# A change to a kernel

A Trainium2 kernel in raw Bass. Each change is traced through the code before it is run; then its result is given, and at the end why.

## The inputs

From the reference program:

~~~python
kernel_name = 'mk_conv_attn_hybrid_d2_conv_nchw256_r4_ddac19'
~~~

The reference program's inputs, by name, type and shape:

~~~text
x: float32 [4, 64, 56, 56]
L0_conv_w1c: float32 [32, 64]
L0_conv_b1c: float32 [32]
L0_conv_w2c: float32 [32, 64]
L0_conv_b2c: float32 [32]
L0_conv_w3c: float32 [64, 64]
L0_conv_b3c: float32 [64]
L0_conv_bn1_g: float32 [32]
L0_conv_bn1_b: float32 [32]
L0_conv_bn1_m: float32 [32]
L0_conv_bn1_v: float32 [32]
L0_conv_cw1: float32 [32, 32]
L0_conv_bn2_g: float32 [32]
L0_conv_bn2_b: float32 [32]
L0_conv_bn2_m: float32 [32]
L0_conv_bn2_v: float32 [32]
L0_conv_cw2: float32 [8, 32]
L0_conv_cw2_b: float32 [8]
L1_attn_att_w: float32 [192]
L1_attn_z_w: float32 [64, 128]
L1_attn_z_b: float32 [64]
L1_attn_r_w: float32 [64, 128]
L1_attn_r_b: float32 [64]
L1_attn_f_w: float32 [64, 128]
L1_attn_f_b: float32 [64]
L1_ffn_Wg: float32 [64, 8]
L1_ffn_bg: float32 [8]
L1_ffn_W1: float32 [8, 64, 256]
L1_ffn_b1: float32 [8, 256]
L1_ffn_W2: float32 [8, 256, 64]
L1_ffn_b2: float32 [8, 64]
~~~

## The kernel

This version passes the check below. Parts that the changes do not touch are left out, as marked.

~~~python
from contextlib import ExitStack
import numpy as np
import concourse.bass as bass
from concourse import mybir
F32 = mybir.dt.float32
F16 = mybir.dt.float16
ALU = mybir.AluOpType
ACT = mybir.ActivationFunctionType
AX = mybir.AxisListType
B, C, H, W = 4, 64, 56, 56
PIX = H * W
PAIRS = B // 2
K, PAD = 7, 3
# ... lines 14 to 20 left out
STEPS = 2 * K
# ... lines 22 to 163 left out
                act.wait_ge(bn_ready, 1)
                x2v = x2p[:, :].rearrange("p (r c) -> p r c", c=WP)
                for k in range(NCH):
                    act.wait_ge(conv_done, k + 1)
                    ps = psx[:, k % 2, :, 0:CH]
                    rows = slice(PAD + k * ROWS, PAD + (k + 1) * ROWS)
                    act.activation(x1[:, k * CH:(k + 1) * CH], ps[:, 0, :], ACT.Identity,
                                   bias=tmp[:, 2:3], scale=tmp[:, 0:1]).then_inc(evac_done, 1)
                    act.activation(x2v[:, rows, PAD:PAD + W], ps[:, 1, :].rearrange("p (r c) -> p r c", c=W),
                                   ACT.Identity, bias=tmp[:, 3:4], scale=tmp[:, 0:1]).then_inc(evac_done, 1)
                    for s in range(2):
                        x3v = x3st[:, s, 0:PADDED].rearrange("p (r c) -> p r c", c=WP)
                        act.activation(x3v[:, rows, PAD:PAD + W],
                                       ps[:, 2 + s, :].rearrange("p (r c) -> p r c", c=W), ACT.Identity,
                                       bias=vec("b3b" if s else "b3a")).then_inc(evac_done, 1)
            @block.tensor
            def _(pe):
                pe.wait_ge(c_in, 16)
                pe.wait_ge(bn_ready, 1)
                pe.transpose(psx[:, 1, 0, 0:128], cwt[:, :], mat("ident")).then_inc(cw_turned, 1)
                pe.wait_ge(moments, 1)
                pe.matmul(psx[:, 0, 0, 0:4], mat("pair_mean"), mom[:, :, :].rearrange("p t m -> p (t m)"),
                          start=True, stop=True).then_inc(grouped, 1)
                for k in range(NCH):
                    if k == 1:
                        pe.wait_ge(cw_copied, 1)
                    if k >= 2:
                        pe.wait_ge(evac_done, 4 * (k - 1))
                    for o, name, i in ((0, "w1", 0), (1, "w2", 0), (2, "w3", 0), (3, "w3", PAIRS)):
                        for t in range(PAIRS):
                            if k == 0 and o == 0:
                                pe.wait_ge(xn_ready, t + 1)
                            part = slice(64 * t, 64 * t + 64)
                            ins = pe.matmul(psx[part, k % 2, o, 0:CH], mat(name, i + t)[:, part],
                                            xn[:, t, k * CH:(k + 1) * CH], start=True, stop=True,
                                            tile_position=(0, 64 * t))
                    ins.then_inc(conv_done, 1)
def conv_main(nc, x, cst, front, win, x3_dram, x3_sent, conv_out, tres_in, last_in):
    with ExitStack() as ctx:
        def sb(name, shape, dt=F32):
            return ctx.enter_context(nc.sbuf_tensor(name, shape, dt))
        def psum(name, shape):
            return ctx.enter_context(nc.psum_tensor(name, shape, F32))
        def sem(name):
            return ctx.enter_context(nc.semaphore(name))
        diff = sb("cm_diff", [128, 2, NQ, CH])
        hid = sb("cm_hid", [128, 2, 2, 2, CH])
        lg = sb("cm_lg", [128, 2, STEPS, CH])
        prod = sb("cm_prod", [128, 2, NQ, CH])
        top = sb("cm_top", [128, CH])
        topb = sb("cm_topb", [128, CH])
        tq = sb("cm_tq", [32, 3, CH])
        dsum = sb("cm_dsum", [128, CH])
        rden = sb("cm_rden", [128, CH])
        cout = sb("cm_cout", [128, 2, CH])
        ps_hid = psum("cm_ps_hid", [128, 2, 2, BANK])
        ps_lg = psum("cm_ps_lg", [128, BANK])
        ps_acc = psum("cm_ps_acc", [128, 2, BANK])
        ps_den = psum("cm_ps_den", [128, BANK])
        sub_done = sem("cm_sub_done")
        relu_done = sem("cm_relu_done")
        hid_done = sem("cm_hid_done")
        hrelu_done = sem("cm_hrelu_done")
        logit_done = sem("cm_logit_done")
        logit_out = sem("cm_logit_out")
        run_done = sem("cm_run_done")
        top_done = sem("cm_top_done")
        shift_done = sem("cm_shift_done")
        exp_done = sem("cm_exp_done")
        win_in = [sem(f"cm_win_in{a}") for a in range(2)]
        prod_done = sem("cm_prod_done")
        acc_done = sem("cm_acc_done")
        acc_out = sem("cm_acc_out")
        den_done = sem("cm_den_done")
        den_out = sem("cm_den_out")
        rden_done = sem("cm_rden_done")
        out_done = sem("cm_out_done")
        out_sent = sem("cm_out_sent")
        out_free = sem("cm_out_free")
        lanes_done = sem("cm_lanes_done")
# ... lines 244 to 250 stand in the diff
            return cst[:, a:a + n]
        def vec(name):
            a = CONV_COLS["vec"][0] + VEC[name]
            return cst[:, a:a + 1]
        def schedule(eng, body):
            body(0, 0, 0)
            body(1, 1, 1)
            with eng.Fori(0, (NCH - 3) // 2) as it:
                body(it * 2 + 2, 0, None)
                body(it * 2 + 3, 1, None)
            body(NCH - 1, (NCH - 1) % 2, NCH - 1)
            body(NCH, NCH % 2, NCH)
            body(NCH + 1, (NCH + 1) % 2, NCH + 1)
        tres, xa = tokens_of_front(front), second_window(win)
        def stage(i, par, known, j, d):
            back, k = divmod(j - d, STEPS)
            if known is not None and not 0 <= known + back < NCH:
                return None
            return i + back, (par + back) % 2, k
        with nc.Block() as block:
            @block.sync
            def _(sp):
                sp.sem_inc(out_free, 1)
                sp.wait_ge(x3_sent, 64)
                def body(i, par, known):
                    if known is None or known < NCH:
                        if known is None or known >= 2:
                            sp.wait_ge(prod_done, (i - 1) * HALVES)
                        for q in range(NQ):
                            src = bass.AP(tensor=x3_dram.tensor, offset=q + i * (ROWS * WP),
                                          ap=[[SP * STAGE, B * NH], [STAGE, SP], [1, WIN]])
                            sp.dma_start(win[32 * q:32 * q + 32, par, :, :], src).then_inc(win_in[par], 16)
                    if known is None or known >= 2:
                        c = i - 2
                        sp.wait_ge(out_done, c + 1)
                        for r in range(4):
                            dst = bass.AP(tensor=conv_out.tensor, offset=r * PIX + c * CH,
                                          ap=[[C * PIX, B], [SP * PIX, NH], [4 * PIX, 2], [1, CH]])
                            sp.dma_start(dst, cout[32 * r:32 * r + 32, :, :]).then_inc(out_sent, 16)
                        sp.wait_ge(out_sent, (c + 1) * 64)
                        sp.sem_inc(out_free, 1)
                    if known == NCH:
                        sp.wait_ge(sub_done, NCH * STEPS)
                        sp.wait_ge(prod_done, (NCH - 1) * HALVES)
                        for t in range(PAIRS):
                            fetch(t, slice(0, PIX - CH), tres_in[t])
                            sp.dma_start(xa[:, t, :], x[2 * t:2 * t + 2].rearrange("b c h w -> (b c) (h w)")) \
                                .then_inc(tres_in[t], 16)
                def fetch(t, cut, arrived):
                    sp.dma_start(tres[:, t, cut], conv_out[2 * t:2 * t + 2].rearrange("b c n -> (b c) n")[:, cut]) \
                        .then_inc(arrived, 16)
                schedule(sp, body)
                for t in range(PAIRS):
                    fetch(t, slice(PIX - CH, PIX), last_in[t])
            @block.gpsimd
            def _(pool):
                for a in range(2):
                    pool.memset(lg[96:128, a, 1::2, :], 0.0).then_inc(lanes_done, 1)
            @block.vector
            def _(v):
                def sub(i, par, j, early):
                    dy, x0, n = taps(j)
                    if not early:
                        v.wait_ge(hid_done, i * HALVES + 2 * (j - 1))
                    a = bass.AP(tensor=front, offset=i * CH, ap=[[PIX + PADDED, 128], [0, n], [1, CH]])
                    b = bass.AP(tensor=front, offset=i * (ROWS * WP) + PIX + dy * WP + x0,
                                ap=[[PIX + PADDED, 128], [1, n], [WP, ROWS], [1, W]])
                    v.tensor_tensor(diff[:, j % 2, 0:n, :].rearrange("p n (r c) -> p n r c", c=W),
                                    a.rearrange("p n (r c) -> p n r c", c=W), b, ALU.subtract).then_inc(sub_done, 1)
                def running(c, par, k):
                    n = 32 * taps(k)[2]
                    v.wait_ge(logit_out, c * STEPS + k + 1)
                    if k == 0:
                        v.tensor_copy(top[:, :], lg[:, par, k, :]).then_inc(run_done, 1)
                    else:
                        v.wait_ge(run_done, c * STEPS + k)
                        v.tensor_tensor(top[0:n, :], top[0:n, :], lg[0:n, par, k, :], ALU.max).then_inc(run_done, 1)
                def across(c):
                    v.wait_ge(gathered, c + 1)
                    v.tensor_tensor(tq[:, 0, :], top[0:32, :], tq[:, 0, :], ALU.max).then_inc(top_done, 1)
                    v.tensor_tensor(tq[:, 1, :], tq[:, 1, :], tq[:, 2, :], ALU.max).then_inc(top_done, 1)
                    v.wait_ge(top_done, c * TOPS + 2)
                    v.tensor_tensor(tq[:, 0, :], tq[:, 0, :], tq[:, 1, :], ALU.max).then_inc(top_done, 1)
                def shift(c, par, k):
                    n = 32 * taps(k)[2]
                    if k == 0:
                        v.wait_ge(topb_done, c + 1)
                    v.tensor_tensor(lg[0:n, par, k, :], lg[0:n, par, k, :], topb[0:n, :],
                                    ALU.subtract).then_inc(shift_done, 1)
                def product(c, par, k, known_c):
                    dy, x0, n = taps(k)
                    if known_c == 0 and k == 0:
                        v.wait_ge(lanes_done, 2)
                    if k == 0:
                        v.wait_ge(win_in[par], window_count(c, par, known_c))
                    v.wait_ge(exp_done, c * STEPS + k + 1)
                    for hs in range(2):
                        if not (known_c == 0 and k == 0):
                            v.wait_ge(acc_done, c * HALVES + 2 * k + hs - 1)
                        wv = win[:, par, 4 * hs:4 * hs + 4, dy * WP:(dy + ROWS) * WP] \
                            .rearrange("p s (r c) -> p s r c", c=WP)[:, :, :, x0:x0 + W]
                        ev = lg[:, par, k, :].unsqueeze(1).broadcast_to([128, 4, CH])
                        v.tensor_tensor(prod[:, hs, :, :].rearrange("p s (r c) -> p s r c", c=W), wv,
                                        ev.rearrange("p s (r c) -> p s r c", c=W), ALU.mult).then_inc(prod_done, 1)
                def window_count(c, par, known_c):
                    return 64 * (c // 2 + 1) if known_c is not None else (c - par) * 32 + 64
                def output(c):
                    v.wait_ge(den_out, c + 1)
                    v.reciprocal(rden[:, :], rden[:, :]).then_inc(rden_done, 1)
                    v.wait_ge(rden_done, c + 1)
                    v.tensor_tensor(cout[:, :, :], cout[:, :, :], rden[:, :].unsqueeze(1).broadcast_to([128, 2, CH]),
                                    ALU.mult).then_inc(out_done, 1)
                def body(i, par, known):
                    for j in range(STEPS):
                        at = stage(i, par, known, j, -1)
                        if at:
                            sub(*at, early=(known == 0 and at[2] < 2 and j < 2))
                        at = stage(i, par, known, j, STEPS + SHIFT_D)
                        if at:
                            shift(*at)
                        at = stage(i, par, known, j, 2)
                        if at:
                            running(*at)
                        back = stage(i, par, known, j, STEPS + SUM_D)
                        if back:
# ... lines 376 to 382 stand in the diff
            @block.scalar
            def _(act):
                def front(i, par, j):
                    n = taps(j)[2]
                    act.wait_ge(sub_done, i * STEPS + j + 1)
                    act.activation(diff[:, j % 2, 0:n, :], diff[:, j % 2, 0:n, :], ACT.Relu).then_inc(relu_done, 1)
                def hidden(i, par, j, known):
                    n = taps(j)[2]
                    for a in range(2):
                        m = min(2, n - 2 * a)
                        act.wait_ge(hid_done, i * HALVES + 2 * j + a + 1)
                        if not (known == 0 and j < 2):
                            act.wait_ge(logit_done, i * STEPS + j - 1)
                        act.activation(hid[:, j % 2, a, 0:m, :], ps_hid[:, a, 0:m, 0:CH], ACT.Relu,
                                       bias=vec("t2")).then_inc(hrelu_done, 1)
                def exponent(c, par, k):
                    n = 32 * taps(k)[2]
                    act.wait_ge(shift_done, c * STEPS + k + 1)
                    act.activation(lg[0:n, par, k, :], lg[0:n, par, k, :], ACT.Exp).then_inc(exp_done, 1)
                def logits(c, par, k, known_c):
                    n = 32 * taps(k)[2]
                    act.wait_ge(logit_done, c * STEPS + k + 1)
                    if known_c is None or known_c >= 2:
                        act.wait_ge(acc_done, (c - 2) * HALVES + 2 * k + 2)
                    act.activation(lg[0:n, par, k, :], ps_lg[0:n, 0:CH], ACT.Identity,
                                   bias=vec("cw2b")[0:n]).then_inc(logit_out, 1)
                def gather(c):
                    act.wait_ge(run_done, (c + 1) * STEPS)
                    for q in range(1, NQ):
                        ins = act.copy(tq[:, q - 1, :], top[32 * q:32 * q + 32, :])
                    ins.then_inc(gathered, 1)
                def scatter(c):
                    act.wait_ge(top_done, (c + 1) * TOPS)
                    for q in range(NQ):
                        ins = act.copy(topb[32 * q:32 * q + 32, :], tq[:, 0, :])
                    ins.then_inc(topb_done, 1)
                def body(i, par, known):
                    for j in range(STEPS):
                        at = stage(i, par, known, j, -1)
                        if at:
                            front(*at)
                        at = stage(i, par, known, j, 0)
                        if at:
                            hidden(*at, known)
                        at = stage(i, par, known, j, 3)
                        if at and j == 2:
                            scatter(at[0])
                        if j == SUM_D + 1 and (known is None or known >= 2):
                            act.wait_ge(den_done, i - 1)
                            act.copy(rden[:, :], ps_lg[:, 0:CH]).then_inc(den_out, 1)
                        at = stage(i, par, known, j, STEPS + EXP_D)
                        if at:
                            exponent(*at)
                        at = stage(i, par, known, j, 1)
                        if at:
                            logits(*at, known_c=at[0] if known is not None else None)
                        at = stage(i, par, known, j, 2)
                        if at and j == 1:
                            gather(at[0])
                        if j == SUM_D - 1 and (known is None or known >= 2):
                            act.wait_ge(acc_done, (i - 1) * HALVES)
                            act.wait_ge(out_free, i - 1)
                            act.copy(dsum[:, :], ps_den[:, 0:CH])
                            act.copy(cout[:, :, :], ps_acc[:, :, 0:CH]).then_inc(acc_out, 1)
                front(0, 0, 0)
                schedule(act, body)
            @block.tensor
            def _(pe):
                def hidden(i, par, j, known):
                    n = taps(j)[2]
                    pe.wait_ge(relu_done, i * STEPS + j + 1)
                    for a in range(2):
                        m = min(2, n - 2 * a)
                        if not (known == 0 and j == 0):
                            pe.wait_ge(hrelu_done, i * HALVES + 2 * j + a - 1)
                        for b in range(m):
                            ins = pe.matmul(ps_hid[:, a, b, 0:CH], mat("cw1"), diff[:, j % 2, 2 * a + b, :],
                                            start=True, stop=True)
                        ins.then_inc(hid_done, 1)
                def logits(c, par, k, known_c, den_chunk):
                    if not (known_c == 0 and k == 0):
                        pe.wait_ge(logit_out, c * STEPS + k)
                    if den_chunk is not None:
                        pe.wait_ge(acc_out, den_chunk + 1)
                        pe.matmul(ps_lg[:, 0:CH], mat("tap_sum_all"), dsum[:, :], start=True,
                                  stop=True).then_inc(den_done, 1)
                        pe.wait_ge(den_out, den_chunk + 1)
                    n = taps(k)[2]
                    for q in range(n):
                        if q % 2 == 0:
                            pe.wait_ge(hrelu_done, c * HALVES + 2 * k + q // 2 + 1)
                        ins = pe.matmul(ps_lg[32 * q:32 * q + 32, 0:CH], mat("cw2", 32), hid[:, k % 2, q // 2, q % 2, :],
                                        start=True, stop=True, tile_position=(0, 32 * q))
                    ins.then_inc(logit_done, 1)
                def sums(c, par, k, known_c):
                    if k == 0 and known_c == 0:
                        pe.wait_ge(lanes_done, 2)
                    if k == 0 and known_c != 0:
                        pe.wait_ge(acc_out, c)
                    r = k % NQ
                    pe.wait_ge(exp_done, c * STEPS + k + 1)
                    pe.matmul(ps_den[32 * r:32 * r + 32, 0:CH], mat("tap_sum", 32), lg[:, par, k, :],
                              start=(k < NQ), stop=(k >= STEPS - NQ), tile_position=(0, 32 * r))
                    for hs in range(2):
                        pe.wait_ge(prod_done, c * HALVES + 2 * k + hs + 1)
                        for r in range(4):
                            ins = pe.matmul(ps_acc[32 * r:32 * r + 32, hs, 0:CH], mat("tap_sum", 32),
                                            prod[:, hs, r, :], start=(k == 0), stop=(k == STEPS - 1),
                                            tile_position=(0, 32 * r))
                        ins.then_inc(acc_done, 1)
                def body(i, par, known):
                    for j in range(STEPS):
                        at = stage(i, par, known, j, 0)
                        if at:
                            hidden(*at, known)
                        den = i - 2 if j == SUM_D + 1 and (known is None or known >= 2) else None
                        at = stage(i, par, known, j, 1)
                        if at:
                            logits(*at, known_c=at[0] if known is not None else None, den_chunk=den)
                        elif den is not None:
# ... lines 503 to 505 left out
                        at = stage(i, par, known, j, STEPS + SUM_D)
                        if at:
                            sums(*at, known_c=at[0] if known is not None else None)
# ... lines 509 to 530 left out
def columns_of(k):
    return slice(k * CH, (k + 1) * CH) if isinstance(k, int) else bass.ds(k * CH, CH)
def column_of(k):
    return slice(k, k + 1) if isinstance(k, int) else bass.ds(k, 1)
# ... lines 535 to 538 left out
def attention(nc, tok, tres, xa, xhat, xT, xs, vh, vl, wa, attn, tres_in, last_in, t1_dram, in_t):
    with ExitStack() as ctx:
# ... lines 541 to 626 left out
        def before(b, q, n):
            return (b - 1, NCH + q - n) if isinstance(q, int) and q < n else (b, q - n)
        def first_bank(k):
            return ps_s[:, k % 4 // 2, k % 2, 0:CH]
        with nc.Block() as block:
# ... lines 632 to 666 left out
            def _(pe):
# ... lines 668 to 686 left out
                def rough_scores(b, q, i, par, e):
# ... lines 688 to 690 left out
                    elif e == 0 and not (b == 0 and isinstance(q, int) and q == 0):
# ... lines 692 to 695 left out
                    queries = slice(start, start + NORM) if isinstance(q, int) else bass.ds(start, NORM)
                    pe.matmul(ps_m[0:NORM, (e + par) % 2, 0:CH], vh[:, b, queries], xs[:, b, kb * CH:(kb + 1) * CH],
                              start=True, stop=True).then_inc(rough_done, 1)
                def scores(m, k, n, par, s, a):
                    if a == 0 and s < SL - 1 and not (isinstance(n, int) and n == 0 and s < 2):
# ... lines 701 to 708 left out
                def sums(m, n, par, s, a):
                    if a == 0:
                        if s == 0 and not (isinstance(n, int) and n == 0):
# ... lines 712 to 742 left out
                def body(b, q, i, par):
                    step = (b, q) if isinstance(q, int) else None
# ... lines 745 to 783 left out
            def _(act):
# ... lines 785 to 788 left out
                def body(b, q, i, par):
                    step = (b, q) if isinstance(q, int) else None
# ... lines 791 to 845 left out
            def _(v):
# ... lines 847 to 923 left out
                def divide(m, k, n, par):
                    v.wait_ge(den_done, n + 1)
                    if not (isinstance(n, int) and n == 0):
# ... lines 927 to 932 left out
                def body(b, q, i, par):
                    step = (b, q) if isinstance(q, int) else None
# ... lines 935 to 962 left out
def gates_and_experts(nc, tok, ffn_c, wa, xhat, xT, attn, tres, in_t, t1_dram, out):
    with ExitStack() as ctx:
# ... lines 965 to 968 left out
        R = NT * 2
# ... lines 970 to 1063 left out
        with nc.Block() as block:
# ... lines 1065 to 1082 left out
            def _(pe):
# ... lines 1084 to 1169 left out
                def body(b, k, u, before):
                    def hidden(j):
                        n = order(j // HP2)[j % HP2][0]
                        behind = len(hidden_banks(b))
                        if b == 1 and isinstance(k, int) and j < 4:
# ... lines 1175 to 1187 left out
                    if b % 2 == 0 and isinstance(k, int) and k == 0:
                        pe.wait_ge(stacked[b // 2], 64)
                    if b < 2 and isinstance(k, int) and k == 0:
# ... lines 1191 to 1608 left out
~~~

## The check

Each version is built for the chip and then run in the instruction-level simulator with its race detector on. The run must end, and the outputs must be finite and agree with the reference within bounds. A version can fail by a data race, a semaphore race, a deadlock, NaN or inf, wrong values, a read of memory that it has not written, or a refusal by the build. The simulator fills memory that was never written with NaN and refuses most reads of bytes that still belong to an earlier tile.

## Change 1, to the kernel above

~~~diff
--- before.py
+++ after.py
@@ -244,7 +244,7 @@
         gathered = sem("cm_gathered")
         topb_done = sem("cm_topb_done")
         TOPS = 3
-        SHIFT_D, EXP_D, SUM_D = 2, 3, 4
+        SHIFT_D, EXP_D, SUM_D = 3, 4, 5
         HALVES = 2 * STEPS
         def mat(name, n=128):
             a = CONV_COLS[name][0]
@@ -376,7 +376,7 @@
                             product(*back, known_c=back[0] if known is not None else None)
                         if at and j == 1:
                             across(at[0])
-                        if j == 6 and (known is None or known >= 2):
+                        if j == SUM_D + 2 and (known is None or known >= 2):
                             output(i - 2)
                 sub(0, 0, 0, True)
                 schedule(v, body)
~~~

### Trace

1. The diff, in order. Hunk one: `SHIFT_D, EXP_D, SUM_D` go from 2, 3, 4 to 3, 4, 5. This delays by one step the shift (`lg`, `topb`, `shift_done`), the exponent (`exp_done`), the product and the sums (`prod`, `ps_acc`, `ps_den`), and the evacuation at `j == SUM_D - 1` and the denominator at `j == SUM_D + 1`. Hunk two: `output(i - 2)` moves from j == 6 to `j == SUM_D + 2` = 7. No shape, tile or semaphore is added.

2. Constants: K = 7, so STEPS = 14, HALVES = 28, TOPS = 3. `stage` uses `divmod(j - d, STEPS)`. With d = 19 the product and sums of chunk i-2, k=13, fall at trip i, j=4 (4-19 = -15 gives back -2, k 13). Chunk i-1, k=0, falls at j=5.

3. Is the evacuation still between two chunks? ScalarE at j=4 waits `acc_done` (i-1)*28, which is met by PE's sums at j=4 of the same trip. PE at j=5 begins chunk i-1 with `pe.wait_ge(acc_out, c)`, c = i-1; the evacuation of chunk i-2 brings acc_out to i-1. This holds, in trip 2 (counts 28 and 1) as in the last trip, NCH+1.

4. Denominator: at j=6 PE waits `acc_out` i-1, writes `ps_lg` and increments den_done. ScalarE at j=6 waits den_done i-1 and copies to `rden` before its own logits call. VectorE at j=7 waits den_out i-1. Both sides moved together, so no cycle appears here. PE's leading wait, `logit_out`, is met by ScalarE's logits at j=5, which precede that point.

5. Does slot reuse in `lg` survive? Logits of chunk c, k, run at step 14c+k+1 and wait `acc_done` (c-2)*28+2k+2. The sums for that now sit at 14(c-2)+k+19 = 14c+k-9, still ten steps earlier. That acc_done follows prod_done, so the readers of `lg` are covered by the wait. The window reload waits `prod_done` (i-1)*28, a count that is independent of the distances.

6. Start of the shift: scatter of chunk i-1 is on ScalarE at j=2 (d=3, j-3 = -1, k=13). `shift` with k=0 is on VectorE at j=3 and waits `topb_done` c+1. The read after write is closed by that wait.

7. Now the end of the shift against the next scatter, since `topb` is a single buffer. Chunk c, k=13, is shifted at d = 17: j-17 = -15 gives j=2 of trip c+2. Before the change it was j=1, where `shift(*at)` precedes `across(at[0])` in the body.
Take c=0. VectorE in trip 2: j=1 has sub, shift(0,12), running(1,13), then `across(1)`, whose third op brings top_done to 6. Then j=2 has sub(2,3), and only then shift(0,13), reading `topb[0:n, :]`.
ScalarE in trip 2, j=2: front(2,3), hidden(2,2), then scatter(1), which waits `top_done` 6 and copies into all of `topb`.

8. Does anything else hold scatter(1) behind shift(0,13)? The candidates:
- `top_done` 6 comes from across(1), which VectorE issues before shift(0,13).
- front(2,3) waits `sub_done` 32, given by sub(2,3), also issued ahead of that shift.
- hidden(2,2) waits `hid_done` up to 62 from PE, whose input is relu_done 31 from front(2,2).
- The latest exponent ScalarE has passed is at j=1, d=18: k=11, `shift_done` 12. Exponent(0,12) stands after the scatter in the body, and exponent(0,13), the one needing shift_done 14, is at j=3.
None follows shift(0,13). In the other direction, `shift` waits `topb_done` only at k=0, so k=13 is not held either. Would the values at least be safe? No: the overwritten maximum belongs to chunk 1, while k=13 of chunk 0 still needs chunk 0's.

9. How wide is the overlap? `n = 32 * taps(k)[2]`; the body of `taps` is left out, but n is at least one 32-partition group, and scatter writes all four, so the bytes meet. The engines run in parallel and synchronise only through semaphores, as the Trainium skill's big-picture page states. A read on VectorE and a write on ScalarE of `topb` are therefore unordered. The pair recurs every trip from 2 on.

10. Remaining places: `output` waits out_done through the usual counts, and `out_free` i-1 is raised by SP after the previous store. The last body, NCH+1, contains j=4 and j=7, so nothing drops off the end. No deadlock shows.

11. Weighing: the write-after-read on `topb` is unordered on every schedule, and the race detector meets it in trip 2, before any output comparison. Wrong maxima in the softmax would be a later symptom. The forecast is a data race between scatter(c+1) and shift(c,13).

Verdict before the run: it fails with a data race (chance of passing: 4 in 100).

### Result

The version failed with a data race.

~~~text
RaceCondition: Single-core race (core 0)
WRITE(cm_topb) without proper synchronization with prior op READ(cm_topb) which is DVE instruction #165, but this WRITE is only synchronized with DVE instructions through #164.
Prior Instruction I-745 : DVE TensorTensor out=[dt.float32@cm_lg_set+5824:[[12544, 96], [1, 448]]] in=[dt.float32@cm_lg_set+5824:[[12544, 96], [1, 448]], dt.float32@cm_topb_set:[[448, 96], [1, 448]]] op=AluOpType.subtract  update:S[cm_shift_done]++1
Current Instruction I-2150 : ACT TensorCopy wait:S[cm_top_done]>=R[Activation_tmp_2147] out=[dt.float32@cm_topb_set:[[448, 32], [1, 448]]] in=[dt.float32@cm_tq_set:[[1344, 32], [1, 448]]] 
~~~

## Trying a fix

Steps 7 and 8 found this. DVE #165 is shift(0, 13), reading 96 partitions of `topb`; the ACT write is scatter(1)'s first copy, synchronized only through #164. Before the copies, scatter(c) needs `shift_done` at c * STEPS, covering chunk c-1's last read while keeping the new distances.

~~~diff
--- before.py
+++ after.py
@@ -414,4 +414,6 @@
                 def scatter(c):
                     act.wait_ge(top_done, (c + 1) * TOPS)
+                    if not (isinstance(c, int) and c == 0):
+                        act.wait_ge(shift_done, c * STEPS)
                     for q in range(NQ):
                         ins = act.copy(topb[32 * q:32 * q + 32, :], tq[:, 0, :])
~~~

For scatter(1) the count is 14, reached exactly by shift(0, 13), so all four copies follow the last read. The new risk is a cycle: that shift needs only sub(2, 3) and across(1) ahead of it, whose inputs ScalarE and PE supply before the scatter. The next chunk's shifts wait on `topb_done`, so the count cannot run past. The last scatter, in trip NCH, is served likewise. A hidden fault of the other moved stages remains possible, but their counts agree. Chance of passing: 91 in 100.

The patched version passed the check.

The run confirms that the wait orders the copies behind the reads, with no deadlock; the patched version was not run on a chip. The patch cures the fault and gives up the overlap of scatter(c) with chunk c-1's last shift. The fourth copy waits longer than it needs, as k = 13 reads 96 partitions. "needs only sub(2, 3) and across(1)" is false: `product(0, 10)` and `running(1, 13)` also stand ahead, with their inputs supplied before the scatter.

## Why change 1 failed

The deciding rule comes from the Trainium skill's big-picture page: engines synchronise only through semaphores. With `SHIFT_D` = 2 the last shift fell at j = 1, ahead of `across(1)` on VectorE's queue, so the wait on `top_done` covered it.

On a chip the hazard is real, since nothing orders the write after the read. ScalarE must first finish `front(2,3)` and `hidden(2,2)`, so corruption would depend on timing (not run).

The trace in hindsight. The forecast was right. Steps 7 and 8 decided it. False words: step 8, "the overwritten maximum belongs to chunk 1": chunk 0's maximum is overwritten by chunk 1's. Step 9, "recurs every trip from 2 on": trip NCH+1 has no scatter, because `stage` returns None there, so the last pair is in trip NCH. Step 3, "as in the last trip, NCH+1": no chunk begins there at j = 5, as `stage` returns None, so only the wait of the evacuation on `acc_done` is left to hold. Step 7 leaves `product(0, 10)` out of what VectorE issues at j = 1; that does not change the order it argues from. Step 9 lacked the body of `taps`; the message shows 96 partitions. Step 10, "`output` waits out_done": `output` waits for `den_out` and `rden_done` and raises `out_done`, for which SP waits. Step 4 did not cover the left-out `elif` branch, which the last two trips take. The patched version completes, so what steps 4 and 10 say of deadlock holds in the simulator. No second fault showed.

To carry over. When a pipeline distance grows, check every buffer that is written again, above all a single one such as `topb`: its last reader may slip behind the event that licenses the next writer. Where it does, a wait by the writer that covers that reader cures it, as here.
